# A change to a kernel

A Trainium2 kernel in raw Bass. Each change is traced through the code before it is run; then its result is given, and at the end why.

## The inputs

From the reference program:

~~~python
kernel_name = 'mk_xattn_ffn_d4_seqx_r8_6f6f52'
~~~

The reference program's inputs, by name, type and shape:

~~~text
x: float32 [4, 256, 256]
ctx_2048: float32 [4, 256, 256]
mask_BxSx4224_bf0: bool [4, 256, 528]
L0_xattn_Wq: float32 [256, 256]
L0_xattn_Wk: float32 [64, 256]
L0_xattn_Wv: float32 [64, 256]
L0_xattn_Wfc: float32 [256, 256]
L0_xattn_bfc: float32 [256]
L0_ffn_gate_w: float32 [256, 8]
L0_ffn_w1: float32 [8, 256, 128]
L0_ffn_b1: float32 [8, 128]
L0_ffn_w2: float32 [8, 128, 256]
L0_ffn_b2: float32 [8, 256]
L0_ffn_shared_w1: float32 [256, 256]
L0_ffn_shared_b1: float32 [256]
L0_ffn_shared_w2: float32 [256, 256]
L0_ffn_shared_b2: float32 [256]
L1_xattn_wq: float32 [256, 256]
L1_xattn_wk: float32 [256, 256]
L1_xattn_wv: float32 [256, 256]
L1_xattn_wo: float32 [256, 256]
L1_ffn_w1: float32 [1024, 256]
L1_ffn_w2: float32 [256, 1024]
L2_xattn_Wq: float32 [256, 256]
L2_xattn_Wk: float32 [256, 256]
L2_xattn_Wv: float32 [256, 256]
L2_ffn_W_fc: float32 [1024, 256]
L2_ffn_W_proj: float32 [256, 1024]
L3_xattn_Wq: float32 [256, 256]
L3_xattn_bq: float32 [256]
L3_xattn_Wkv: float32 [256, 512]
L3_xattn_bkv: float32 [512]
L3_xattn_Wp: float32 [256, 256]
L3_xattn_bp: float32 [256]
L3_ffn_router_w: float32 [256, 8]
L3_ffn_w1: float32 [8, 256, 1024]
L3_ffn_w2: float32 [8, 512, 256]
L3_ffn_w_gate: float32 [256, 1024]
L3_ffn_w_up: float32 [256, 1024]
L3_ffn_w_down: float32 [1024, 256]
~~~

## The kernel

This version passes the check below. Parts that the changes do not touch are left out, as marked.

~~~python
from contextlib import ExitStack
import numpy as np
import concourse.bass as bass
from concourse import mybir
F32 = mybir.dt.float32
BF16 = mybir.dt.bfloat16
U8, U16 = mybir.dt.uint8, mybir.dt.uint16
U32 = mybir.dt.uint32
I32 = mybir.dt.int32
ACT = mybir.ActivationFunctionType
ALU = mybir.AluOpType
AX = mybir.AxisListType
P = 128
BATCH, SEQ, D = 4, 256, 256
TOK = BATCH * SEQ
NT = TOK // P
NC = D // P
HALF = TOK // 2
# ... lines 19 to 21 left out
class Core:
    def __init__(self, nc, ctx):
        self.nc, self.ctx, self.serial, self.used, self.old = nc, ctx, 0, [], []
        self.X = self.sb(ctx, "X", [P, NT, D], F32)
        self.XN = self.sb(ctx, "XN", [P, NT, D], F32)
        self.XT = self.sb(ctx, "XT", [P, NC, TOK], F32)
        self.W2E = self.sb(ctx, "W2E", [P, 8, 4 * D], F32)
        both = self.W2E[:, :, :].rearrange("p e n -> p (e n)")
# ... lines 30 to 37 left out
        self.PS = ctx.enter_context(nc.psum_tensor("PS", [P, 8, 512], F32))
# ... lines 39 to 42 left out
    def sb(self, ctx, name, shape, dt):
        self.serial += 1
        return ctx.enter_context(self.nc.sbuf_tensor(f"sb_{name}_{self.serial}", shape, dt))
    def sem(self, name):
        self.serial += 1
        handle = self.nc.alloc_semaphore(f"{name}_{self.serial}")
        self.used.append(handle)
        return handle
# ... lines 51 to 60 left out
    def bank(self, b):
        return self.PS[:, b, :]
# ... lines 63 to 66 left out
        self.eng, self.sem, self.n = eng, sem, 0
# ... lines 68 to 112 left out
def layer_norm(core, weights, ahead=None, ahead_features=None, at_once=False):
# ... lines 114 to 120 left out
    with ExitStack() as ctx:
# ... lines 122 to 127 left out
        with nc.Block() as block:
# ... lines 129 to 162 left out
            def _(act):
                for half in range(2):
                    T = slice(HN * half, HN * half + HN)
# ... lines 166 to 176 left out
            def _(dve):
                for half in range(2):
                    T = slice(HN * half, HN * half + HN)
# ... lines 180 to 194 left out
def out_project(core, Wo, bias_dram):
# ... lines 196 to 198 left out
    with ExitStack() as ctx:
        BB = core.sb(ctx, "bias_all", [P, D], F32)
        with nc.Block() as block:
# ... lines 202 to 224 left out
            def _(act):
                act.preload_act_table_set("sqrt_and_others")
                for half in range(2):
                    act.wait_ge(transposed, 2 * half + 1)
                    act.activation(core.XT[:, 0, half * HALF:(half + 1) * HALF], core.bank(2 * half),
                                   ACT.Copy).then_inc(evacuated, 1)
            @block.vector
            def _(dve):
                for half in range(2):
                    dve.wait_ge(transposed, 2 * half + 2)
                    dve.tensor_copy(core.XT[:, 1, half * HALF:(half + 1) * HALF],
                                    core.bank(2 * half + 1)).then_inc(start, 1)
                dve.wait_ge(loaded, 16)
                for t in range(NT):
                    dve.tensor_tensor(core.X[:, t, :], core.X[:, t, :], BB[:, :], ALU.add).then_inc(biased, 1)
                for u in range(NT // 2):
                    dve.wait_ge(projected, u + 1)
                    dve.wait_ge(biased, 2 * u + 2)
                    dve.tensor_tensor(core.X[:, 2 * u:2 * u + 2, :],
                                      core.PS[:, 4 + u, :].rearrange("p (t d) -> p t d", d=D),
                                      core.X[:, 2 * u:2 * u + 2, :], ALU.add).then_inc(added, 1)
# ... lines 246 to 252 left out
def attention_l0(core, Wq, Wk, Wv, VE, q8, k8, ones_dram, scale, prefetch):
# ... lines 254 to 257 left out
    units = [("k", 0, KD, th) for th in range(2)] + [("q", c, P, th) for c in range(NC) for th in range(2)]
    NU = len(units)
# ... lines 260 to 263 left out
    shared = []
# ... lines 265 to 290 left out
    with ExitStack() as ctx:
# ... lines 292 to 307 left out
        with nc.Block() as block:
# ... lines 309 to 362 left out
            def _(pe):
                def wait_shared(event):
                    n = place_of[event]
                    if n >= 3:
                        kind, i = shared[n - 3]
                        pe.wait_ge({"max": maxed, "turn_max": max_out, "turn": normed}[kind], i + 1)
# ... lines 369 to 474 left out
            def _(act):
                def copy_max(n):
# ... lines 477 to 480 left out
                    act.activation(MT[:, h, :], core.bank_bf16(shared_bank(("turn_max", n)))[0:PARTS * PER, 0:HALF],
                                   ACT.Copy).then_inc(max_out, 1)
                def take_sum(s):
# ... lines 484 to 487 left out
                    act.activation(OS[:, g % 2, b * SEQ:(b + 1) * SEQ], core.PS[:, 4, 0:SEQ],
                                   ACT.Copy).then_inc(summed, 1)
                for n in range(NU + 1):
                    if n < NU:
                        m = units[n][2]
                        act.wait_ge(projected, n + 1)
                        act.activation(part(n, 0), core.PS[0:m, n, :], ACT.Copy).then_inc(high, 1)
                    if n >= 1:
                        u, m = n - 1, units[n - 1][2]
                        act.wait_ge(rest, u + 1)
                        act.activation(part(u, 1), R[0:m, u, :], ACT.Copy).then_inc(middle, 1)
# ... lines 499 to 513 left out
            def _(dve):
                def find_max(m):
                    g, b, j = m // MAXES, m % MAXES // PER, m % PER
                    dve.wait_ge(max_scored, m + 1)
                    dve.tensor_reduce(NM[:, g, 2 * b:2 * b + 2, j:j + 1],
                                      core.bank(shared_bank(("max", m))).rearrange("p (u k) -> p u k", k=SEQ),
                                      axis=AX.X, op=ALU.max, negate=True).then_inc(maxed, 1)
# ... lines 521 to 551 left out
        ins = pe.matmul(core.bank(bank), Wm[:, c, oc * P:(oc + 1) * P], src[:, c, th * HALF:(th + 1) * HALF],
                        start=(c == 0), stop=(c == NC - 1))
    return ins
def attention_l2(core, Wq, Wv, q8, k8, block_mean, zeros, eps, scale, ffn_weights):
# ... lines 556 to 561 left out
    units = [(name, oc, th) for oc in range(NC) for name in ("k", "q") for th in range(2)]
    NU = len(units)
# ... lines 564 to 572 left out
    (q_projected, v_projected, squared, meaned, logged, inverted, scaled, high, rest, middle,
     low, eps_set, mean_in, padded, cleared, ones, v_out, zeroed, stored_q0, stored_1,
     scored, exped, mixed, summed, turned, divided, normed, x_added) = (core.sem(n) for n in names)
    stored_k0 = [core.sem(f"stored_k0_{i}") for i in range(PARTS)]
    q_in, k_in = ([core.sem(f"{n}{i}") for i in range(RING)] for n in ("q_in", "k_in"))
    with ExitStack() as ctx:
# ... lines 579 to 604 left out
        SC = core.sb(ctx, "group_scale", [P, 32], BF16)
        with nc.Block() as block:
# ... lines 607 to 720 left out
            def _(pool):
# ... lines 722 to 750 left out
                for g in range(GROUPS):
# ... lines 752 to 764 left out
                    for half in range(2):
                        piece = lambda T: T[:, 4 * half:4 * half + 4, PER * R8 * g:PER * R8 * (g + 1)]
                        pool.wait_ge(normed, 2 * g + half + 1)
                        pool.tensor_tensor(piece(core.X), piece(core.X), piece(core.XN), ALU.add).then_inc(x_added, 1)
            @block.scalar
            def _(act):
# ... lines 771 to 779 left out
                for u in range(NU):
# ... lines 781 to 783 left out
                    act.activation(SD[:, u % 2, :], core.bank(mean_bank(u)), ACT.Ln, bias=EP[:, 0:1]).then_inc(logged, 1)
# ... lines 785 to 797 left out
            def _(dve):
                def norm(g):
                    for half in range(2):
                        O = core.bank(6 + half).rearrange("p (t j n) -> p t j n", j=PER, n=32)
# ... lines 802 to 835 left out
                def quantise_weights(i, m):
                    part_of = lambda T, k: T[:, k * QUARTER:(k + 1) * QUARTER]
                    if m < 4:
                        if m == 0:
                            dve.wait_ge(cast, i + 1)
                        dve.tensor_reduce(GS[:, 8 * m:8 * m + 8], by_group(part_of(WB, m)), axis=AX.X, op=ALU.add,
                                          apply_absolute_value=True).then_inc(reduced, 1)
                    elif m == 4:
# ... lines 844 to 846 left out
                        dve.tensor_scalar(SC[:, :], GS[:, :], 1.0 / GROUP, 1e-8, ALU.mult, ALU.max).then_inc(scaled_w, 1)
                    else:
                        k = (m - 5) % 4
                        dve.wait_ge(scaled_w, i + 1)
                        S = SC[:, 8 * k:8 * k + 8].unsqueeze(2).to_broadcast([P, 8, GROUP])
# ... lines 852 to 874 left out
                for t in range(NT):
                    dve.wait_ge(x_added, 2 * (GROUPS - 1) + t // 4 + 1)
                    core.row_stats(dve, t)
def moe_gelu(core, ctx, W1, W2, B1, B2, GW):
    nc = core.nc
    E, EX = 8, 10
    logits, taken, vmax, diff, ex, gated, turned, turned_out, up, acted, down, added, biased, completed = (core.sem(n) for n in (
        "logits", "taken", "vmax", "diff", "ex", "gated", "turned", "turned_out", "up", "acted", "down", "added",
        "biased", "completed"))
    units = [(e, th) for e in range(EX) for th in range(2)]
    NU = len(units)
# ... lines 886 to 891 left out
    G = core.sb(ctx, "gates", [P, NT, EX], F32)
    GT = core.sb(ctx, "gates_T", [EX, TOK], F32)
    H = core.sb(ctx, "hidden", [P, 2, HALF], F32)
    with nc.Block() as block:
        @block.tensor
        def _(pe):
            def go_down(u):
                e, th = units[u]
                pe.wait_ge(acted, u + 1)
                if u == 1:
                    pe.wait_ge(taken, 1)
                if u >= 2:
                    pe.wait_ge(added, 4 * (u - 1))
                for j in range(4):
                    ins = pe.matmul(core.PS[:, 4 + 2 * (u % 2) + j // 2, (j % 2) * D:(j % 2 + 1) * D],
                                    H[:, u % 2, j * P:(j + 1) * P], W2[:, e, :], start=True, stop=True)
                ins.then_inc(down, 1)
# ... lines 909 to 913 left out
            for u, (e, th) in enumerate(units):
                if u >= 4:
                    pe.wait_ge(acted, u - 3)
                for c in range(NC):
                    ins = pe.matmul(core.bank(u % 4), W1[:, c, e * P:(e + 1) * P],
                                    core.XT[:, c, th * HALF:(th + 1) * HALF], start=(c == 0), stop=(c == NC - 1))
                ins.then_inc(up, 1)
                if u >= 1:
                    go_down(u - 1)
            pe.wait_ge(gated, 1)
            pe.wait_ge(acted, NU - 2)
            for t in range(NT):
                ins = pe.transpose(core.PS[0:EX, t // 4, (t % 4) * P:(t % 4 + 1) * P], G[:, t, :], core.identf[:, :])
            ins.then_inc(turned, 1)
            go_down(NU - 1)
# ... lines 929 to 934 left out
        def _(act):
            act.wait_ge(diff, 1)
            act.activation(EG[:, :], DF[:, :], ACT.Exp).then_inc(ex, 1)
            for u, (e, th) in enumerate(units):
                act.wait_ge(up, u + 1)
                if u >= 2:
                    act.wait_ge(down, u - 1)
                act.activation(H[:, u % 2, :], core.bank(u % 4), ACT.Gelu, bias=B1[:, e:e + 1]).then_inc(acted, 1)
            act.wait_ge(turned, 1)
            act.activation(GT[0:EX, :], core.PS[0:EX, 0:2, :].rearrange("p b n -> p (b n)"), ACT.Copy
# ... lines 945 to 947 left out
        def _(dve):
# ... lines 949 to 961 left out
            chain(dve.tensor_scalar(DN[:, :], EG[:, :], 1.0, None, ALU.add))
# ... lines 963 to 965 left out
            for k, g in enumerate((G1, G2)):
# ... lines 967 to 969 left out
            chain(dve.memset(G[:, :, E:EX], 1.0))
            dve.tensor_tensor(G[:, :, 0:E], O[0][:, :, :], O[1][:, :, :], ALU.add).then_inc(gated, 1)
            dve.wait_ge(gated, 1)
            for u, (e, th) in enumerate(units):
                dve.wait_ge(down, u + 1)
                if u >= 2:
                    dve.wait_ge(added, 4 * (u - 1))
                for j in range(4):
                    t = 4 * th + j
                    dve.scalar_tensor_tensor(out=core.X[:, t, :],
                                             in0=core.PS[:, 4 + 2 * (u % 2) + j // 2, (j % 2) * D:(j % 2 + 1) * D],
                                             scalar=G[:, t, e:e + 1], in1=core.X[:, t, :],
                                             op0=ALU.mult, op1=ALU.add).then_inc(added, 1)
            dve.wait_ge(biased, 1)
            dve.wait_ge(added, 4 * NU)
            for b in range(4):
                dve.tensor_tensor(core.X[:, 2 * b:2 * b + 2, :], core.bank(b).rearrange("p (t d) -> p t d", d=D),
                                  core.X[:, 2 * b:2 * b + 2, :], ALU.add).then_inc(completed, 1)
            for t in range(NT):
                dve.wait_ge(completed, t // 2 + 1)
                core.row_stats(dve, t)
def route(core, ctx, GW, slots, bank):
    nc = core.nc
# ... lines 993 to 998 stand in the diff
    L = core.sb(ctx, "logit", [P, NT, E], F32)
    M8 = core.sb(ctx, "top", [P, NT, 8], F32)
    IX = core.sb(ctx, "top_index", [P, NT, 8], U32)
    IF = core.sb(ctx, "top_index_f", [P, NT, 8], F32)
    DF, EX, DN = (core.sb(ctx, n, [P, NT], F32) for n in ("gap", "gap_exp", "denominator"))
    O = [core.sb(ctx, f"onehot{k}", [P, NT, E], F32) for k in range(2)]
    MB = core.sb(ctx, "chosen", [P, NT, E], BF16)
    BEFORE = core.sb(ctx, "before", [P, P], F32)
    BEFORE_B = core.sb(ctx, "before_b", [P, P], BF16)
    ONES = core.sb(ctx, "ones", [P, P], BF16)
    NB = core.sb(ctx, "blocks_of", [P, E], F32)
    END = core.sb(ctx, "end", [P, E], F32)
    START = core.sb(ctx, "start", [P, E], F32)
    AT = core.sb(ctx, "slot_of_choice", [P, NT, E], F32)
    PICK = core.sb(ctx, "picked", [P, NT, E], F32)
    SF = core.sb(ctx, "slot_f", [P, NT], F32)
    BI = core.sb(ctx, "block_i", [P, BLOCKS], I32)
    BF = core.sb(ctx, "block_f", [P, BLOCKS], F32)
    EF = core.sb(ctx, "block_expert_f", [P, BLOCKS], F32)
    def pool_part(pool):
# ... lines 1019 to 1023 left out
        pool.iota(BI[:, :], pattern=[[1, BLOCKS]], base=0, channel_multiplier=0).then_inc(made, 1)
        pool.wait_ge(drawn, 2)
        pool.tensor_copy(BEFORE_B[:, :], BEFORE[:, :]).then_inc(made, 1)
    def pe_logits(pe):
        for t in range(NT):
            for c in range(NC):
                ins = pe.matmul(core.PS[:, bank, t * E:(t + 1) * E], core.XT[:, c, t * P:(t + 1) * P],
                                GW[:, c, :], start=(c == 0), stop=(c == NC - 1))
        ins.then_inc(logits, 1)
    def pe_counts(pe):
        pe.wait_ge(made, 3)
        pe.wait_ge(masked, 1)
        pe.matmul(core.PS[:, bank, 0:NT * E], BEFORE_B[:, :], MB[:, :, :].rearrange("p t e -> p (t e)"),
                  start=True, stop=False)
        for back in range(1, NT):
            pe.matmul(core.PS[:, bank, back * E:NT * E], ONES[:, :],
                      MB[:, 0:NT - back, :].rearrange("p t e -> p (t e)"), start=False, stop=(back == NT - 1))
        for t in range(NT):
            ins = pe.matmul(core.PS[:, bank, NT * E:NT * E + E], ONES[:, :], MB[:, t, :],
                            start=(t == 0), stop=(t == NT - 1))
        ins.then_inc(counted, 1)
    def act_part(act):
        act.wait_ge(diff, 1)
        act.activation(EX[:, :], DF[:, :], ACT.Exp).then_inc(ex, 1)
    chain = Chain(nc.vector, core.sem("dve_chain"))
    def dve_choose(dve):
        dve.wait_ge(logits, 1)
        chain(dve.tensor_copy(L[:, :, :], core.PS[:, bank, 0:NT * E].rearrange("p (t e) -> p t e", e=E)))
# ... lines 1052 to 1063 left out
        dve.tensor_tensor(MB[:, :, :], O[0][:, :, :], O[1][:, :, :], ALU.add).then_inc(masked, 1)
        dve.wait_ge(ex, 1)
        chain(dve.tensor_scalar(DN[:, :], EX[:, :], 1.0, None, ALU.add))
        chain(dve.reciprocal(G[0][:, :], DN[:, :]))
        chain(dve.tensor_tensor(G[1][:, :], EX[:, :], G[0][:, :], ALU.mult))
    def dve_place(dve):
        dve.wait_ge(made, 3)
        chain(dve.tensor_copy(BF[:, :], BI[:, :]))
        dve.wait_ge(counted, 1)
        chain(dve.tensor_scalar(NB[:, :], core.PS[:, bank, NT * E:NT * E + E], (P - 1) / 2.0, 1.0 / P, ALU.add, ALU.mult))
        chain(dve.tensor_scalar(NB[:, :], NB[:, :], MAGIC, MAGIC, ALU.add, ALU.subtract))
        chain(dve.tensor_copy(END[:, :], NB[:, :]))
        for e in range(1, E):
            chain(dve.tensor_tensor(END[:, e:e + 1], END[:, e - 1:e], NB[:, e:e + 1], ALU.add))
        chain(dve.tensor_tensor(START[:, :], END[:, :], NB[:, :], ALU.subtract))
        chain(dve.tensor_scalar(START[:, :], START[:, :], float(P), None, ALU.mult))
        chain(dve.tensor_tensor(AT[:, :, :], core.PS[:, bank, 0:NT * E].rearrange("p (t e) -> p t e", e=E),
                                START[:, :].unsqueeze(1).to_broadcast([P, NT, E]), ALU.add))
# ... lines 1082 to 1098 stand in the diff
    units = ([("shared", 0, k) for k in range(SC)] + [("block", None, b) for b in range(BLOCKS)]
# ... lines 1100 to 1128 stand in the diff
    with nc.Block() as block:
# ... lines 1130 to 1145 stand in the diff
                                            bass.IndirectOffsetOnAxis(ap=SLOT[k][:, t:t + 1], axis=0)
                                            ).then_inc(gathered[t], 16)
        @block.sync
        def _(sp):
            sp.wait_ge(scattered, 16 * 2 * NT)
            for b in range(BLOCKS):
                if b >= XRING:
# ... lines 1153 to 1159 stand in the diff
        def _(pe):
            expert = {}
            def turn_x(b):
                pe.wait_ge(x_in[b % XRING], 16 * (b // XRING + 1))
                if b >= 1:
                    pe.wait_ge(x_out, b)
                for c in range(NC):
                    ins = pe.transpose(core.PS[:, 4, c * P:(c + 1) * P], XB[:, b % XRING, c * P:(c + 1) * P],
                                       core.identf[:, :])
                ins.then_inc(x_turned, 1)
            def go_up(u):
                kind, half, i = units[u]
                if u >= 2:
                    pe.wait_ge(hidden, u - 1)
                if kind == "block":
                    if i == 0:
                        pe.wait_ge(routed, 1)
                    pe.wait_ge(x_out, i + 1)
                    expert[i] = pe.value_load(EB[0:1, i:i + 1], min_val=0, max_val=7)
                for side in range(2):
                    for c in range(NC):
                        if kind == "shared":
                            x = WGU[:, side, c, i * P:(i + 1) * P]
                            w = core.XT[:, c, half * HALF:(half + 1) * HALF]
                        else:
                            x = XBT[:, i % 2, c, :]
                            w = W1[:, bass.ds(expert[i], 1), (c * 2 + side) * HID:(c * 2 + side + 1) * HID
                                   ].rearrange("p e n -> p (e n)")
                        ins = pe.matmul(core.bank(2 * (u % 2) + side), x, w, start=(c == 0), stop=(c == NC - 1))
                ins.then_inc(up, 1)
            def turn_hidden(b):
# ... lines 1191 to 1232 stand in the diff
                    kind, half, i = units[n]
# ... lines 1234 to 1259 stand in the diff
            def merge(t):
                dve.wait_ge(gathered[t], 32)
                for k, Y in enumerate((Y1, Y2)):
                    if k:
# ... lines 1264 to 1292 stand in the diff
    with ExitStack() as ctx:
        QT = core.sb(ctx, "l1_QT", [P, NC, TOK], F32)
        KT = core.sb(ctx, "l1_KT", [P, NC, TOK], F32)
        VN = core.sb(ctx, "l1_VN", [P, NT, D], F32)
        VC = core.sb(ctx, "l1_VC", [P, NT, D], F32)
        OT = core.sb(ctx, "l1_OT", [P, NC, TOK], F32)
        E = core.sb(ctx, "l1_E", [P, 2, 2 * SEQ], F32)
        EN = core.sb(ctx, "l1_EN", [P, 2, 2 * SEQ], F32)
        ET = core.sb(ctx, "l1_ET", [P, 2, 4, P], F32)
        NM = core.sb(ctx, "l1_NM", [P, NT], F32)
        NB = core.sb(ctx, "l1_NB", [P, NT], F32)
        ZS = core.sb(ctx, "l1_ZS", [P, NT], F32)
        RZ = core.sb(ctx, "l1_RZ", [P, NT], F32)
        VF = core.sb(ctx, "l3_vf", [P, NC, TOK], F32)
# ... lines 1307 to 1311 left out
        with nc.Block() as block:
# ... lines 1313 to 1322 left out
            def _(pe):
                n = 0
                for Wm in (Wq, Wk):
                    for oc in range(NC):
                        for th in range(2):
                            if n >= 4:
                                pe.wait_ge(v3_out, (n - 4) // 2 + 1)
                            for c in range(NC):
                                ins = pe.matmul(core.bank(n), Wm[:, c, oc * P:(oc + 1) * P],
                                                core.XT[:, c, th * HALF:(th + 1) * HALF],
# ... lines 1333 to 1343 left out
            def copies():
                n = 0
                for T in (QT, KT):
                    for oc in range(NC):
                        for th in range(2):
                            yield n, T[:, oc, th * HALF:(th + 1) * HALF], core.bank(n)
                            n += 1
                for b in range(4):
                    yield 8 + b, VN[:, 2 * b:2 * b + 2, :], core.bank(b).rearrange("p (t d) -> p t d", d=D)
            @block.scalar
            def _(act):
# ... lines 1355 to 1357 left out
                for n, dst, src in copies():
                    if n % 2 == 0:
                        act.wait_ge(projected, n + 1)
                        act.activation(dst, src, ACT.Copy).then_inc(copied_a, 1)
# ... lines 1362 to 1372 left out
            def _(dve):
                chain = Chain(dve, core.sem("dve_chain"))
                dve.wait_ge(v3_out, NC)
                chain(dve.tensor_reduce(SV, VF[:, :, :], axis=AX.X, op=ALU.max, apply_absolute_value=True))
# ... lines 1377 to 1385 left out
        with nc.Block() as block:
            @block.tensor
            def _(pe):
                def scores(t):
# ... lines 1390 to 1392 left out
                    for half, T in enumerate((core.CT, KT)):
# ... lines 1394 to 1436 left out
            def _(act):
                for t in range(NT + 2):
                    if t < NT:
# ... lines 1440 to 1442 left out
                        act.activation(E[:, t % 2, :], core.bank(t % 2), ACT.Exp, bias=NB[:, t:t + 1], scale=scale,
                                       accum_out=ZS[:, t:t + 1]).then_inc(exped, 1)
                    if 1 <= t < NT + 1:
# ... lines 1446 to 1449 left out
                        act.activation(ET[:, u % 2].rearrange("p k q -> p (k q)"), core.bank(2 + u % 2),
                                       ACT.Copy).then_inc(turned_out, 1)
                act.preload_act_table_set("sqrt_and_others")
            @block.vector
            def _(dve):
# ... lines 1455 to 1459 left out
                def add(u):
                    dve.wait_ge(projected, u + 1)
                    dve.tensor_tensor(core.X[:, u, :], core.PS[:, 6 + u % 2, 0:D], core.X[:, u, :],
                                      ALU.add).then_inc(added, 1)
                for t in range(NT + 3):
                    if t < NT:
                        dve.wait_ge(scored, t + 1)
                        dve.reduce_max(NM[:, t:t + 1], core.bank(t % 2), axis=AX.X).then_inc(maxed, 1)
# ... lines 1468 to 1478 left out
                    if t >= 3:
                        add(t - 3)
# ... lines 1481 to 1485 left out
def ffn_ternary(core, W1, W2, Wk3, bk3, KB3):
    nc = core.nc
    HID = 4 * D
    HC = HID // P
    with ExitStack() as ctx:
# ... lines 1491 to 1502 left out
        H = core.sb(ctx, "h_all", [P, NT, HID], F32)
        G = core.sb(ctx, "g_once", [P, 2, HID], F32)
# ... lines 1505 to 1523 left out
        with nc.Block() as block:
# ... lines 1525 to 1555 left out
            def _(dve):
# ... lines 1557 to 1574 left out
                dve.tensor_scalar(XQ[:, :, :].rearrange("p t d -> p (t d)"), TMP[:, :], -MAGIC, None,
                                  ALU.add).then_inc(ready, 1)
# ... lines 1577 to 1580 left out
        up, once, twice, weights, squared, squared_v, maxed, rooted, rounded, quant, turned, turned_out, down, added = (
            core.sem(n) for n in ("up", "once", "twice", "weights", "squared", "squared_v", "maxed", "rooted",
                                  "rounded", "quant", "turned",
                                  "turned_out", "down", "added"))
        with nc.Block() as block:
            @block.tensor
            def _(pe):
                for t in range(NT):
# ... lines 1589 to 1594 left out
                    ins.then_inc(up, 1)
                for t in range(NT + 1):
# ... lines 1597 to 1604 left out
                    if t >= 1:
# ... lines 1606 to 1614 left out
                        ins.then_inc(down, 1)
            @block.scalar
            def _(act):
                for t in range(NT):
                    act.wait_ge(up, t + 1)
# ... lines 1620 to 1624 left out
                    act.activation(H[:, t, :], G[:, t % 2, :], ACT.Gelu).then_inc(twice, 1)
# ... lines 1626 to 1634 left out
                for t in range(NT):
                    act.wait_ge(turned, t + 1)
                    if t >= 2:
                        act.wait_ge(down, t - 1)
                    act.activation(HQT[:, t % 2].rearrange("p k q -> p (k q)"), core.bank_bf16(4 + t % 2),
                                   ACT.Copy).then_inc(turned_out, 1)
            @block.vector
            def _(dve):
# ... lines 1643 to 1658 left out
                for t in range(NT + 2):
                    if t < NT:
                        dve.tensor_scalar(H[:, t, :], H[:, t, :], st["f2"][:, t:t + 1], MAGIC,
                                          ALU.mult, ALU.add).then_inc(rounded, 1)
# ... lines 1663 to 1665 left out
                        dve.tensor_scalar(HQ[:, t % 2, :], H[:, t, :], -MAGIC, None, ALU.add).then_inc(quant, 1)
                    if t >= 2:
                        u = t - 2
                        dve.wait_ge(down, u + 1)
                        dve.scalar_tensor_tensor(out=core.X[:, u, :], in0=core.PS[:, 6 + u % 2, 0:D],
                                                 scalar=st["deq2"][:, u:u + 1], in1=core.X[:, u, :],
                                                 op0=ALU.mult, op1=ALU.add).then_inc(added, 1)
# ... lines 1673 to 1677 left out
def ffn_relu2(core, W1, W2, KB, k16, experts):
    nc = core.nc
    HID = 4 * D
    HC = HID // P
# ... lines 1682 to 1694 left out
    units = [(th, k) for th in range(2) for k in range(HC)]
    NU = len(units)
    down_bank = lambda t: core.PS[:, 3 + t // 2, (t % 2) * D:(t % 2 + 1) * D] if t < 4 else core.PS[
        :, (2, 5, 6, 7)[t - 4], 0:D]
    with ExitStack() as ctx:
        R = core.sb(ctx, "relu", [P, 2, HALF], F32)
        H = core.sb(ctx, "h", [P, 2, HC, HALF], F32)
# ... lines 1702 to 1711 left out
        pair = lambda T, b: T[:, 2 * b:2 * b + 2, :]
# ... lines 1713 to 1715 left out
        with nc.Block() as block:
# ... lines 1717 to 1741 left out
            def _(pe):
                def go_up(n):
# ... lines 1744 to 1749 left out
                    ins.then_inc(up, 1)
                def go_down(t, k):
                    return pe.matmul(down_bank(t).rearrange("p (c n) -> p c n", c=NC),
                                     H[:, t // 4, k, (t % 4) * P:(t % 4 + 1) * P], down_weights[:, :, k, :],
                                     start=(k == 0), stop=(k == HC - 1))
                def mean(th):
                    pe.wait_ge(pooled, HC * (th + 1))
# ... lines 1757 to 1762 left out
                pe.wait_ge(squared, HC)
                for j in range(4):
                    for k in range(HC):
                        ins = go_down(j, k)
                    ins.then_inc(down, 1)
# ... lines 1768 to 1773 left out
                for k in range(HC):
                    pe.wait_ge(squared, HC + k + 1)
                    for t in range(4, 8):
                        ins = go_down(t, k)
                        if k == HC - 1:
                            ins.then_inc(down, 1)
# ... lines 1780 to 1783 left out
            def _(pool):
                pool.memset(ONE[:, :], 1.0).then_inc(one_made, 1)
                for n, (th, k) in enumerate(units):
# ... lines 1787 to 1789 left out
                    else:
                        pool.wait_ge(pooled, n)
                        pool.tensor_tensor(SUM[:, th, :], SUM[:, th, :], S4[:, n % 2, :], ALU.add).then_inc(pooled, 1)
            @block.scalar
            def _(act):
                def root(th):
                    T = slice(4 * th, 4 * th + 4)
                    act.wait_ge(eps_added, th + 1)
                    act.activation(RS[:, T], MS[:, T], ACT.Sqrt).then_inc(rooted, 1)
                for n in range(NU + 1):
                    if n < NU:
                        act.wait_ge(up, n + 1)
                        if n >= 2:
                            act.wait_ge(squared, n - 1)
                        act.activation(R[:, n % 2, :], core.bank(n % 2), ACT.Relu).then_inc(relued, 1)
                    if n >= 1:
# ... lines 1806 to 1810 left out
                        act.activation(S4[:, u % 2, :], H[:, th, k, :], ACT.Square).then_inc(quart, 1)
                    for b in range(NT // 2):
                        if n == 12:
                            act.wait_ge(k_back, b + 1)
                            act.activation(pair(KP[:, 0], b), pair(KB, b), ACT.Copy).then_inc(k_high, 1)
                        if n == 13:
                            act.wait_ge(k_rest, b + 1)
                            act.activation(pair(KP[:, 1], b), pair(KR, b), ACT.Copy).then_inc(k_middle, 1)
# ... lines 1819 to 1821 left out
            def _(dve):
# ... lines 1823 to 1852 left out
                for n, (th, k) in enumerate(units):
                    dve.wait_ge(relued, n + 1)
                    dve.tensor_tensor(H[:, th, k, :], R[:, n % 2, :], R[:, n % 2, :], ALU.mult).then_inc(squared, 1)
                    key_step(n)
                for th in range(2):
                    T = slice(4 * th, 4 * th + 4)
# ... lines 1859 to 1864 left out
                    for t in range(4 * th, 4 * th + 4):
                        dve.wait_ge(down, t + 1)
                        dve.scalar_tensor_tensor(out=core.X[:, t, :], in0=down_bank(t), scalar=RS[:, t:t + 1],
                                                 in1=core.X[:, t, :], op0=ALU.mult, op1=ALU.add).then_inc(added, 1)
# ... lines 1869 to 1873 left out
def attention_l3(core, Wq, bq, ks, VI, SQS, experts, all_experts, spare):
# ... lines 1875 to 1882 left out
    units = [(h, t) for h in range(HEADS) for t in range(NT)]
    NU = len(units)
# ... lines 1885 to 1892 left out
    with ExitStack() as ctx:
# ... lines 1894 to 1906 left out
        S = lambda u: core.PS[:, 2 * (u % SRING):2 * (u % SRING) + 2, :].rearrange("p b n -> p (b n)")
# ... lines 1908 to 1917 left out
        with nc.Block() as block:
# ... lines 1919 to 2003 left out
            def _(act):
                for half in range(2):
                    act.wait_ge(q_turned, 2 * half + 1)
                    act.activation(QT[:, 0, half * HALF:(half + 1) * HALF], core.bank_bf16(4 + 2 * half)[:, 0:HALF],
                                   ACT.Copy).then_inc(out_a, 1)
# ... lines 2009 to 2017 left out
            def _(dve):
                for half in range(2):
                    dve.wait_ge(projected, half + 1)
                    dve.tensor_tensor(half_of(QF, half), core.PS[:, 2 * half:2 * half + 2, :].rearrange(
                        "p b (u d) -> p (b u) d", d=D), bq.unsqueeze(1).to_broadcast([P, 4, D]), ALU.add).then_inc(q_copied, 1)
# ... lines 2023 to 2041 left out
                for n in range(NU + LAG + 1):
                    if n < NU:
                        dve.wait_ge(scored, n + 1)
                        dve.tensor_reduce(NM[:, n:n + 1], S(n), axis=AX.X, op=ALU.max, negate=True).then_inc(maxed, 1)
                        h, t = units[n]
                        dve.wait_ge(maxed, n + 1)
                        dve.tensor_scalar(NB[:, n:n + 1], NM[:, n:n + 1], scale_of(h, t), LN255,
                                          ALU.mult, ALU.add).then_inc(biased, 1)
# ... lines 2050 to 2062 left out
def layers_kernel(nc, dram, scratch, out):
    with ExitStack() as ctx:
        core = Core(nc, ctx)
        slot = [0]
        def place(specs):
            W = core.W[slot[0] % 2]
            slot[0] += 1
            at, views, loads = 0, {}, []
# ... lines 2071 to 2090 left out
        layer_norm(core, loads, at_once=True)
# ... lines 2092 to 2126 left out
        layer_norm(core, loads, ahead_features=Wv3)
# ... lines 2128 to 2138 left out
        layer_norm(core, loads, ahead_features=w["L2WkT"])
# ... lines 2140 to 2157 left out
        WD = core.sb(ctx, "L3wd", [P, 8, D], F32)
        WGU = core.W[0][:, 0:4 * TOK].rearrange("p (s c n) -> p s c n", s=2, c=NC)
        shared = [(router[:, :, :], dram["L3router"].rearrange("(c p) n -> p c n", p=P)),
# ... lines 2161 to 2178 left out
def kernel(**inputs):
# ... lines 2180 to 2210 left out
    dram = {k: nc.dram_tensor(k, v.shape, mybir.dt.from_np(v.dtype), kind="ExternalInput").ap()
# ... lines 2212 to 2221 left out
~~~

## The check

Each version is built for the chip and then run in the instruction-level simulator with its race detector on. The run must end, and the outputs must be finite and agree with the reference within bounds. A version can fail by a data race, a semaphore race, a deadlock, NaN or inf, wrong values, a read of memory that it has not written, or a refusal by the build. The simulator fills memory that was never written with NaN and refuses most reads of bytes that still belong to an earlier tile.

## Change 1, to the kernel above

~~~diff
--- before.py
+++ after.py
@@ -993,6 +993,7 @@
     E, BLOCKS = 8, slots // P
     logits, vmax, diff, ex, masked, counted, drawn, made, routed = (core.sem(n) for n in (
         "logits", "vmax", "diff", "ex", "masked", "counted", "drawn", "made", "routed"))
+    placed = core.sem("placed")
     G = [core.sb(ctx, f"gate{k}", [P, NT], F32) for k in range(2)]
     SLOT = [core.sb(ctx, f"slot{k}", [P, NT], U32) for k in range(2)]
     EB = core.sb(ctx, "block_expert", [P, BLOCKS], I32)
@@ -1082,17 +1083,18 @@
         for k in range(2):
             chain(dve.tensor_tensor(PICK[:, :, :], AT[:, :, :], O[k][:, :, :], ALU.mult))
             chain(dve.tensor_reduce(SF[:, :], PICK[:, :, :], axis=AX.X, op=ALU.add))
-            chain(dve.tensor_copy(SLOT[k][:, :], SF[:, :]))
+            dve.tensor_copy(SLOT[k][:, :], SF[:, :]).then_inc(placed, 1)
+            dve.wait_ge(placed, k + 1)
         chain(dve.tensor_scalar(EF[:, :], BF[:, :], END[:, 0:1], None, ALU.is_ge))
         for e in range(1, E - 1):
             chain(dve.scalar_tensor_tensor(out=EF[:, :], in0=BF[:, :], scalar=END[:, e:e + 1], in1=EF[:, :],
                                            op0=ALU.is_ge, op1=ALU.add))
         dve.tensor_copy(EB[:, :], EF[:, :]).then_inc(routed, 1)
-    return G, SLOT, EB, routed, pe_logits, pe_counts, act_part, dve_choose, dve_place, pool_part
+    return G, SLOT, EB, placed, routed, pe_logits, pe_counts, act_part, dve_choose, dve_place, pool_part
 def moe_silu(core, ctx, W1, WGU, WD, GW, xs, ys, out):
     nc = core.nc
     HID, HC = 512, 4
-    G, SLOT, EB, routed, pe_logits, pe_counts, act_route, dve_choose, dve_place, pool_route = route(
+    G, SLOT, EB, placed, routed, pe_logits, pe_counts, act_route, dve_choose, dve_place, pool_route = route(
         core, ctx, GW, xs.shape[0], 4)
     BLOCKS = EB.shape[1]
     SC = 2 * HC
@@ -1100,29 +1102,24 @@
              + [("shared", 1, k) for k in range(SC)])
     NU = len(units)
     block_unit = lambda b: SC + b
-    downs_at = [[] for n in range(NU + 2)]
-    for b in range(BLOCKS):
-        downs_at[block_unit(b) + 2].append(("block", b))
-    for t in range(4):
-        downs_at[SC - 1].append(("shared", t))
-        downs_at[NU + 1].append(("shared", 4 + t))
-    downs = [d for at in downs_at for d in at]
-    down_count = {d: i + 1 for i, d in enumerate(downs)}
+    shared_index = lambda n: n if n < SC else n - BLOCKS
+    SHARED_BANKS = ((6, 7), (6, 4))
     XRING, YRING = 4, 3
     XB = core.sb(ctx, "block_x", [P, XRING, D], F32)
     XBT = core.sb(ctx, "block_xT", [P, 2, NC, P], F32)
     H = core.sb(ctx, "hidden", [P, 2, HID], F32)
     HT = core.sb(ctx, "hidden_T", [P, 2, HC, P], F32)
-    HS = core.sb(ctx, "shared_hidden_T", [P, SC, HALF], F32)
+    HS = core.sb(ctx, "shared_hidden_T", [P, 2, HALF], F32)
     YB = core.sb(ctx, "block_y", [P, YRING, D], F32)
     def hidden_of(n):
         kind, half, i = units[n]
-        return HS[:, i, :] if kind == "shared" else H[:, i % 2, :]
+        return HS[:, i % 2, :] if kind == "shared" else H[:, i % 2, :]
     Y1 = core.XN
     Y2 = W1[:, 0, :].rearrange("p (t d) -> p t d", d=D)
-    (scattered, x_turned, x_out, up, silued, hidden, h_turned, h_out, down, y_out, merged) = (
+    (scattered, x_turned, x_out, up, silued, hidden, h_turned, h_out, down, y_out, merged, shared_down,
+     x_added) = (
         core.sem(n) for n in ("scattered", "x_turned", "x_out", "up", "silued", "hidden", "h_turned", "h_out",
-                              "down", "y_out", "merged"))
+                              "down", "y_out", "merged", "shared_down", "x_added"))
     x_in = [core.sem(f"x_in{i}") for i in range(XRING)]
     y_stored = [core.sem(f"y_stored{i}") for i in range(YRING)]
     gathered = [core.sem(f"gathered{t}") for t in range(NT)]
@@ -1130,16 +1127,16 @@
         @block.gpsimd
         def _(pool):
             pool_route(pool)
-            pool.wait_ge(routed, 1)
             pool.wait_ge(core.xs_cleared, 16)
-            for t in range(NT):
-                for k in range(2):
+            for k in range(2):
+                pool.wait_ge(placed, k + 1)
+                for t in range(NT):
                     pool.indirect_dma_start(xs, bass.IndirectOffsetOnAxis(ap=SLOT[k][:, t:t + 1], axis=0),
                                             core.XN[:, t, :], None).then_inc(scattered, 16)
             pool.wait_ge(scattered, 16 * 2 * NT)
             for r in range(YRING):
                 pool.wait_ge(y_stored[r], 16 * ((BLOCKS - 1 - r) // YRING + 1))
-            pool.wait_ge(down, down_count[("block", BLOCKS - 1)])
+            pool.wait_ge(down, BLOCKS)
             for t in range(NT):
                 for k, Y in enumerate((Y1, Y2)):
                     pool.indirect_dma_start(Y[:, t, :], None, ys,
@@ -1153,7 +1150,10 @@
                     sp.wait_ge(x_turned, b - XRING + 1)
                 sp.dma_start(XB[:, b % XRING, :], xs[b * P:(b + 1) * P, :]).then_inc(x_in[b % XRING], 16)
             for t in range(NT):
-                sp.wait_ge(merged, 2 * (t + 1))
+                if t < NT // 2:
+                    sp.wait_ge(merged, 2 * (t + 1))
+                else:
+                    sp.wait_ge(x_added, t // 2 + 1)
                 sp.dma_start(out[t * P:(t + 1) * P, :], core.X[:, t, :]).then_inc(core.out_stored, 16)
             sp.wait_ge(core.out_stored, 16 * NT)
         @block.tensor
@@ -1191,42 +1191,58 @@
                 pe.wait_ge(hidden, block_unit(b) + 1)
                 if b >= 2:
                     pe.wait_ge(h_out, b - 1)
+                if b == 1:
+                    pe.wait_ge(x_added, 2)
                 for k in range(HC):
                     ins = pe.transpose(core.PS[:, 5 + b % 2, k * P:(k + 1) * P], H[:, b % 2, k * P:(k + 1) * P],
                                        core.identf[:, :])
                 ins.then_inc(h_turned, 1)
-            def go_down(kind, i):
-                if down_count[(kind, i)] >= 2:
-                    pe.wait_ge(y_out, down_count[(kind, i)] - 1)
-                if kind == "shared":
-                    pe.wait_ge(hidden, SC if i < 4 else NU)
-                    for k in range(SC):
-                        ins = pe.matmul(core.PS[:, 7, 0:D], HS[:, k, (i % 4) * P:(i % 4 + 1) * P], WD[:, k, :],
-                                        start=(k == 0), stop=(k == SC - 1))
+            def go_down(b):
+                if b == 0:
+                    pe.wait_ge(x_added, 2)
                 else:
-                    pe.wait_ge(h_out, i + 1)
-                    for k in range(HC):
-                        w = core.W2E[:, bass.ds(expert[i], 1), k * D:(k + 1) * D].rearrange("p e n -> p (e n)")
-                        ins = pe.matmul(core.PS[:, 7, 0:D], HT[:, i % 2, k, :], w, start=(k == 0), stop=(k == HC - 1))
+                    pe.wait_ge(y_out, b)
+                pe.wait_ge(h_out, b + 1)
+                for k in range(HC):
+                    w = core.W2E[:, bass.ds(expert[b], 1), k * D:(k + 1) * D].rearrange("p e n -> p (e n)")
+                    ins = pe.matmul(core.PS[:, 7, 0:D], HT[:, b % 2, k, :], w, start=(k == 0), stop=(k == HC - 1))
                 ins.then_inc(down, 1)
+            def shared_part(n):
+                kind, half, k = units[n]
+                pe.wait_ge(hidden, n + 1)
+                if half and k == 0:
+                    pe.wait_ge(h_out, BLOCKS)
+                    pe.wait_ge(x_out, BLOCKS)
+                for t in range(4):
+                    ins = pe.matmul(core.PS[:, SHARED_BANKS[half][t // 2], t % 2 * D:(t % 2 + 1) * D],
+                                    HS[:, k % 2, t * P:(t + 1) * P], WD[:, k, :], start=(k == 0 and t % 2 == 0), stop=(k == SC - 1 and t % 2 == 1))
+                    ins.then_inc(shared_down, 1)
             pe_logits(pe)
-            for n in range(NU + 2):
+            for n in range(NU + 1):
                 if n < NU:
                     go_up(n)
                 if n == 1:
                     pe_counts(pe)
-                if 1 <= n <= NU and units[n - 1][0] == "block":
+                if n >= 1 and units[n - 1][0] == "shared" and n != SC:
+                    shared_part(n - 1)
+                if n == SC - 1:
+                    shared_part(n)
+                    turn_x(0)
+                    turn_x(1)
+                if n >= 1 and units[n - 1][0] == "block":
                     turn_hidden(units[n - 1][2])
-                for d in downs_at[n]:
-                    if d[0] == "shared":
-                        go_down(*d)
-                if n + 1 < NU and units[n + 1][0] == "block":
-                    turn_x(units[n + 1][2])
-                for d in downs_at[n]:
-                    if d[0] == "block":
-                        go_down(*d)
+                if n < NU and units[n][0] == "block" and units[n][2] + 2 < BLOCKS:
+                    turn_x(units[n][2] + 2)
+                if 2 <= n and units[n - 2][0] == "block":
+                    go_down(units[n - 2][2])
         @block.scalar
         def _(act):
+            def copy_x(b):
+                act.wait_ge(x_turned, b + 1)
+                if b >= 2:
+                    act.wait_ge(up, block_unit(b - 2) + 1)
+                act.activation(XBT[:, b % 2].rearrange("p c n -> p (c n)"), core.PS[:, 4, 0:D], ACT.Copy
+                               ).then_inc(x_out, 1)
             act_route(act)
             for n in range(NU + 1):
                 if n < NU:
@@ -1234,26 +1250,24 @@
                     act.wait_ge(up, n + 1)
                     if kind == "block" and i >= 2:
                         act.wait_ge(h_turned, i - 1)
-                    if kind == "shared" and half:
-                        act.wait_ge(down, down_count[("shared", 3)])
+                    if kind == "shared" and shared_index(n) >= 2:
+                        act.wait_ge(shared_down, 4 * (shared_index(n) - 1))
                     act.activation(hidden_of(n), core.bank(2 * (n % 2)), ACT.Silu).then_inc(silued, 1)
-                if n + 1 < NU and units[n + 1][0] == "block":
-                    b = units[n + 1][2]
-                    act.wait_ge(x_turned, b + 1)
-                    if b >= 2:
-                        act.wait_ge(up, block_unit(b - 2) + 1)
-                    act.activation(XBT[:, b % 2].rearrange("p c n -> p (c n)"), core.PS[:, 4, 0:D], ACT.Copy
-                                   ).then_inc(x_out, 1)
+                if n == SC - 1:
+                    for b in range(2):
+                        copy_x(b)
+                if n < NU and units[n][0] == "block" and units[n][2] + 2 < BLOCKS:
+                    copy_x(units[n][2] + 2)
                 if n >= 1 and units[n - 1][0] == "block":
                     b = units[n - 1][2]
                     act.wait_ge(h_turned, b + 1)
                     if b >= 2:
-                        act.wait_ge(down, down_count[("block", b - 2)])
+                        act.wait_ge(down, b - 1)
                     act.activation(HT[:, b % 2].rearrange("p k n -> p (k n)"), core.bank(5 + b % 2), ACT.Copy
                                    ).then_inc(h_out, 1)
                 if n >= 3 and units[n - 3][0] == "block":
                     b = units[n - 3][2]
-                    act.wait_ge(y_out, down_count[("block", b)])
+                    act.wait_ge(y_out, b + 1)
                     act.dma_start(ys[b * P:(b + 1) * P, :], YB[:, b % YRING, :]).then_inc(y_stored[b % YRING], 16)
         @block.vector
         def _(dve):
@@ -1264,29 +1278,37 @@
                         dve.wait_ge(merged, 2 * t + 1)
                     dve.scalar_tensor_tensor(out=core.X[:, t, :], in0=Y[:, t, :], scalar=G[k][:, t:t + 1],
                                              in1=core.X[:, t, :], op0=ALU.mult, op1=ALU.add).then_inc(merged, 1)
+            def add_shared(half, pair):
+                dve.wait_ge(shared_down, 4 * SC * (half + 1) - 2 + 2 * pair)
+                X = core.X[:, 4 * half + 2 * pair:4 * half + 2 * pair + 2, :].rearrange("p t d -> p (t d)")
+                if half:
+                    dve.wait_ge(merged, 2 * NT)
+                dve.tensor_tensor(X, X, core.bank(SHARED_BANKS[half][pair]), ALU.add).then_inc(x_added, 1)
             dve_choose(dve)
-            for n in range(NU + 2):
-                if n < NU:
-                    dve.wait_ge(silued, n + 1)
-                    dve.tensor_tensor(hidden_of(n), hidden_of(n), core.bank(2 * (n % 2) + 1), ALU.mult
-                                      ).then_inc(hidden, 1)
+            for n in range(NU):
+                dve.wait_ge(silued, n + 1)
+                dve.tensor_tensor(hidden_of(n), hidden_of(n), core.bank(2 * (n % 2) + 1), ALU.mult
+                                  ).then_inc(hidden, 1)
                 if n == 1:
                     dve_place(dve)
-                for kind, i in downs_at[n]:
-                    dve.wait_ge(down, down_count[(kind, i)])
-                    if kind == "block":
-                        if i >= YRING:
-                            dve.wait_ge(y_stored[i % YRING], 16 * (i // YRING))
-                        dve.tensor_copy(YB[:, i % YRING, :], core.PS[:, 7, 0:D]).then_inc(y_out, 1)
-                    else:
-                        dve.tensor_tensor(core.X[:, i, :], core.X[:, i, :], core.PS[:, 7, 0:D], ALU.add
-                                          ).then_inc(y_out, 1)
-                        dve.wait_ge(y_out, down_count[(kind, i)])
-                        if i >= 4:
-                            merge(i)
-                if n == NU - SC + 7:
+                if n == SC - 1:
+                    for pair in range(2):
+                        add_shared(0, pair)
+                if n >= 2 and units[n - 2][0] == "block":
+                    b = units[n - 2][2]
+                    dve.wait_ge(down, b + 1)
+                    if b >= YRING:
+                        dve.wait_ge(y_stored[b % YRING], 16 * (b // YRING))
+                    dve.tensor_copy(YB[:, b % YRING, :], core.PS[:, 7, 0:D]).then_inc(y_out, 1)
+                if n == NU - 2:
+                    dve.wait_ge(x_added, 2)
                     for t in range(4):
                         merge(t)
+                if n == NU - 1:
+                    for t in range(4, NT):
+                        merge(t)
+            for pair in range(2):
+                add_shared(1, pair)
 def attention_l1(core, dram, Wq, Wk, Wv, Wo, xs, bv3, VI, SV):
     nc = core.nc
     scale = 1.0 / np.sqrt(D).item()
~~~

### Trace

1. Inventory, in diff order.
 - `route`: new semaphore `placed`. The two `SLOT[k]` copies increment it instead of the chain semaphore, and it is returned.
 - `moe_silu` header: `downs_at` and `down_count` go; `shared_index` and `SHARED_BANKS=((6,7),(6,4))` arrive; HS shrinks from 8 slots to 2; semaphores `shared_down` and `x_added` are added.
 - Pool: scatters wait on `placed`, k outermost; gathers wait `down >= BLOCKS`.
 - SP: stores for t>=4 wait on `x_added`.
 - PE: `turn_hidden(1)` and `go_down(0)` wait `x_added`; new `shared_part`; `turn_x` runs two blocks ahead.
 - ACT: `copy_x`, HS reuse wait, renumbered `down` and `y_out` waits.
 - DVE: `add_shared`, y copy two trips late, merges at n=NU-2 and NU-1, second-half shared add last.
 Notation: SC=8, B=BLOCKS, n0=8+B, NU=16+B.

2. `route`. Does SF get overwritten (k=1) while the k=0 copy reads it? `dve.wait_ge(placed, k + 1)` sits directly after the copy, so the copy has completed. For k=1 the wait is 2. The increments all come from DVE in order, so no other increment can meet it.

3. Pool. SLOT[0] is read after `placed` 1, SLOT[1] after 2. The removed `routed` wait guarded EB as well, but Pool never reads EB; PE does, under its own `pe.wait_ge(routed, 1)`. Later gathers read both SLOTs, already waited. The gathers write XN, and `scattered` 16*2*NT covers the scatters' reads. They also write `W1[:, 0, :]`; `down >= B` follows the last block's `go_up` on PE through hidden, h_turned and h_out. The ys rows are covered by the `y_stored` waits.

4. Bank 4 at the start. `pe_counts` writes it at n=1 and `dve_place` reads it into NB and AT. `turn_x(0)` at n=7 rewrites it. Is the read finished? x_in comes from SP after `scattered`, which needs both `placed` values, and those follow the chained AT read. The later EF operations read BF and END only. Ordered.

5. PE first trips. n=0: up 0. n=1: up 1, counts, `shared_part(0)` (hidden>=1). n=2: up 2 (hidden>=1), `shared_part(1)`. n=6: `shared_part(5)`. n=7: up 7, `shared_part(6)`, then `shared_part(7)`, `turn_x(0)`, `turn_x(1)`. n=8: `n != SC` prevents a second part 7. Every shared unit is used exactly once. In the second half units n0..NU-1 are taken at n0+1..NU, and the PE loop reaches NU.

6. PSUM flags. At k=0, t=0 starts bank 6, clearing the whole bank's written bits, and writes columns 0:256. t=1 has start=False into 256:512. Would it add to stale data? The Trainium skill's PSUM page says a first matmul clears the bits of the full 2 KiB bank in the quadrants written and that a later one overwrites where bits are clear. Output spans all 128 partitions, so t=1 overwrites and k>=1 accumulates. t=2 does the same for bank 7 (or 4). No other start touches these banks during a half: ups use 0..3, and `turn_x` and `turn_hidden` are outside both shared runs. stop is given only on t odd; `pe_counts` likewise stops on a narrower range than it wrote, and that skill page gives the last flag no effect.

7. HS reuse. ACT at shared index 2 waits `shared_down` 4, unit 0 complete; index 7 waits 24, units 0..5. In half 1, index 8 writes slot 0 and waits 28, past unit 6; index 9 waits 32, past unit 7; index 15 waits 56, past index 13. Slot parity matches because i%2 equals index%2. PE supplies 24 at n=6, before up 7, so no cycle.

8. First add. The waits are 32-2=30 and 32. After unit 7, counts are 29,30,31,32 for t=0..3, so 30 closes bank 6 and 32 closes bank 7. PE still writes bank 7 while DVE reads bank 6: different banks. Bank 6 is next written by `turn_hidden(1)`, after `x_added` 2; bank 7 by `go_down(0)`, also after 2. X as two tiles flattened gives 512 columns against a 512-column bank, one PSUM input only.

9. Block start. ACT at n=7: silu 7, `copy_x(0)`, `copy_x(1)`. PE `turn_x(1)` waits x_out 1, given by `copy_x(0)`. PE n=8: up 8 (x_out 1), `turn_x(2)` (x_out 2). ACT n=8: silu, `copy_x(2)` needs up 9, given. PE n=9: up 9, `turn_hidden(0)` (hidden 9 from DVE trip 8), `turn_x(3)`. ACT n=9: silu, `copy_x(3)` needs x_turned 4; PE reaches it with x_out 3 already given. Then the HT copy of block 0. PE n=10: up, `turn_hidden(1)`, `turn_x(4)`, `go_down(0)` with h_out 1. DVE n=10: hidden 11, then waits down 1. ACT n=11 waits down 1 for HT[0] and y_out 1 for the store. Each wait looks backwards in this order. SP's load 4 waits x_turned 1.

10. Middle block b. XBT[b%2] is rewritten after up of b-2. H[b%2] after h_turned b-1, meaning block b-2 transposed. Bank 5+b%2 after h_out b-1. HT after down b-1. Bank 7 after y_out b. YB slot: y_stored 16*(b//3), with the store of b-3 issued at ACT trip b+8, before DVE trip b+10. All previous buffers are released.

11. End of blocks. PE n0: up n0, `turn_hidden(B-1)`, `go_down(B-2)`. PE n0+1: up, `shared_part(n0)` waits hidden n0+1, h_out B, x_out B. DVE gives hidden n0+1 before its y copy of B-2. ACT gives h_out B in trip n0, needing down B-2, given at PE n0-1. Bank 6 (last transpose) and bank 4 (last x copy) are therefore evacuated. `go_down(B-1)` follows; DVE takes it in trip n0+1. ACT stores B-1 at n0+2, inside its loop.

12. Merges. At DVE trip n0+6 the wait is for gathers, which need stores up to ACT trip n0+2 and down B. Neither needs later DVE work: hidden n0+7 has already been given. Could the first merge meet an unfinished add? `dve.wait_ge(x_added, 2)` closes it. Second-half adds wait `merged` 16 and counts 62, 64: 32+28=60 before unit k=7, then 61..64. The pairs use banks 6 and 4, and PE's last writes there are counted.

13. Stores. t=0..3 wait merged 2,4,6,8, and the shared term is already in. t=4,5 wait x_added 3; t=6,7 wait 4: the final values, as the adds waited for merged 16. No store can see a partial sum.

14. WD is now read at n=1 rather than at n=7. The load lines are left out. The printed PE code never had a wait on WD, and up 0 reads WGU equally without one, so the loads belong to earlier blocks. All uses of `down_count` and `downs_at` in the printed code are gone. SBUF falls; three semaphores are added.

15. Weighing. No fault was found. The riskiest new access is the t odd, k=0 matmul with start=False in banks 6, 7 and 4, closed by the bank-wide clear in `start=(k == 0 and t % 2 == 0)`. Next is the reuse of banks 4 and 6, closed by the h_out and x_out waits of B. Summation order changes only by rounding. The forecast is a pass, with leftover risk in unseen loads and semaphore bookkeeping.

Verdict before the run: it passes the check (chance of passing: 90 in 100).

### Result

The version passed the check. It also gave the right result on a Trainium2 chip.

## Why change 1 passed

A near version failed with a data race:

~~~text
PsumBankConflict: PSUM bank conflict (core 0): DVE READ(PS) and the earlier PE WRITE(PS) both use PSUM bank 6, partitions 0-31, and nothing orders them: the earlier instruction is PE instruction #3655 and engine DVE is only synchronized with PE instructions through #3654.
Prior Instruction I-10569 :  PE Matmult out=[dt.float32@PS_set+3328:[[4096, 128], [1, 256]]] in=[dt.float32@sb_L3wd_393_set+1792:[[2048, 128], [1, 256]], dt.float32@sb_shared_hidden_T_496_set+640:[[1024, 128], [1, 128]]] start_tensor_calc=False stop_tensor_calc=True tile_size=(128, 128) tile_position=(0, 0)  update:S[shared_down_509]++1
[cut]
~~~

From that version to this one (the hunks that bear on the fault; 4 others are left out):

~~~diff
--- before.py
+++ after.py
@@ -1279,11 +1279,10 @@
                     dve.scalar_tensor_tensor(out=core.X[:, t, :], in0=Y[:, t, :], scalar=G[k][:, t:t + 1],
                                              in1=core.X[:, t, :], op0=ALU.mult, op1=ALU.add).then_inc(merged, 1)
-            def add_shared(half, t):
-                dve.wait_ge(shared_down, 4 * SC * (half + 1) - 3 + t)
-                X = core.X[:, 4 * half + t, :]
+            def add_shared(half, pair):
+                dve.wait_ge(shared_down, 4 * SC * (half + 1) - 2 + 2 * pair)
+                X = core.X[:, 4 * half + 2 * pair:4 * half + 2 * pair + 2, :].rearrange("p t d -> p (t d)")
                 if half:
                     dve.wait_ge(merged, 2 * NT)
-                dve.tensor_tensor(X, X, core.PS[:, SHARED_BANKS[half][t // 2], t % 2 * D:(t % 2 + 1) * D], ALU.add
-                                  ).then_inc(x_added, 1)
+                dve.tensor_tensor(X, X, core.bank(SHARED_BANKS[half][pair]), ALU.add).then_inc(x_added, 1)
             dve_choose(dve)
             for n in range(NU):
@@ -1294,6 +1293,6 @@
                     dve_place(dve)
                 if n == SC - 1:
-                    for t in range(4):
-                        add_shared(0, t)
+                    for pair in range(2):
+                        add_shared(0, pair)
                 if n >= 2 and units[n - 2][0] == "block":
                     b = units[n - 2][2]
@@ -1309,6 +1308,6 @@
                     for t in range(4, NT):
                         merge(t)
-            for t in range(4):
-                add_shared(1, t)
+            for pair in range(2):
+                add_shared(1, pair)
 def attention_l1(core, dram, Wq, Wk, Wv, Wo, xs, bv3, VI, SV):
     nc = core.nc
~~~

The easiest place to break was `add_shared`. Unit k=7 makes four matmuls, t=0..3, two to a bank, each with its own increment of `shared_down`. This version waits `4 * SC * (half + 1) - 2 + 2 * pair`: 30 and 32 in the first half, 62 and 64 in the second. So both of a bank's final writes are complete before DVE reads it, while PE may still write the other bank.

The near version waited `4 * SC * (half + 1) - 3 + t`, which is 29 for t=0, and read only columns 0:256. Its message names a PE write at offset 3328 = 6*512 + 256, that is bank 6, columns 256:512. The operand offsets 1792 = 7*256 and 640 = 512 + 128 give k=7, t=1. DVE was synchronized only through #3654, likely t=0, and #3655 was the write. The message does not name the half, since both use bank 6. The columns are disjoint, but the rule comes from the message and the Trainium skill's PSUM page alike: two engines must be kept apart by bank and quadrant, not by address. Reading whole banks at the even counts removes that overlap.

On the other side, `pe.wait_ge(x_added, 2)` holds `go_down(0)` and `turn_hidden(1)` back from banks 7 and 6.

The trace in hindsight. The forecast was right. Step 8 decided it: the counts 29 to 32, with "30 closes bank 6 and 32 closes bank 7", name exactly what the near version lacked, and step 12 repeats it with 62 and 64. Step 15 ranked the start flag as the riskiest access rather than this wait; both are closed.

Step 4 is false in "EF operations read BF and END only": the `scalar_tensor_tensor` trips also read EF through `in1=EF[:, :]`, and the copy to EB reads EF. None reads bank 4, so its conclusion stands.

Step 14, "so the loads belong to earlier blocks", rested on left-out lines. The pass settles in the simulator that WD is ready, and that bank-wide clearing serves t odd; the chip run gave the right result too.

To carry over. When matmuls of several tiles share a PSUM bank and each increments the semaphore, check that another engine's wait covers the last write into that bank, not just the write of the columns it reads.
